# A change to a kernel

A Trainium2 kernel in raw Bass. Each change is traced through the code before it is run; then its result is given, and at the end why.

## The kernel

This version passes the check below. Parts that the changes do not touch are left out, as marked.

~~~python
from contextlib import ExitStack
import concourse.bass as bass
import numpy as np
from concourse import mybir
ALU = mybir.AluOpType
ACT = mybir.ActivationFunctionType
F32 = mybir.dt.float32
F32R = mybir.dt.float32r
F8 = mybir.dt.float8e5
I8 = mybir.dt.int8
I32 = mybir.dt.int32
P = 128
B, S, D = 8, 256, 1024
T = D // P
BW = T * S
HW = BW // 2
CW = BW // 4
HALF = T // 2
QUAD = 32
R0 = 32
R3 = 16
G = 8
TOP_LEVEL = 63.0
ROUND = 12582912.0
CANDS = 3
MASKS = 2
SLOTS = 2
CHUNKS = 3
STEEP = 2.0 ** 60
LAST_SPLIT = 5
UNITS = ((0, 0, HW), (0, HW, HW)) + tuple((b, 0, BW) for b in range(1, B - 1))\
    + ((B - 1, 0, LAST_SPLIT * S), (B - 1, LAST_SPLIT * S, BW - LAST_SPLIT * S))
ORDER = (0, 2, 1, 3, 4, 6, 5, 7)
AHEAD = (20, 28, 36, 43, 50, 57, 64, 64)
def build(nc, x, labels, adapters, thresholds, deltas, zeropoints, w0, a0, b0, w2, b3, a3, out):
    with ExitStack() as ctx:
        def sb(name, shape, dt):
            return ctx.enter_context(nc.sbuf_tensor(name, shape, dt))
        def ps(name, shape):
            return ctx.enter_context(nc.psum_tensor(name, shape, F32))
        def sem(name):
            return ctx.enter_context(nc.semaphore(name))
# ... lines 43 to 45 left out
        x_raw = sb("x_raw", [P, BW], F32)
        x_hi = sb("x_hi", [P, 2, BW], F32R)
        x_lo = sb("x_lo", [P, 2, BW], F32R)
        x2 = sb("x2", [P, SLOTS, BW], F32)
# ... lines 50 to 53 left out
        x3 = sb("x3", [P, BW], F32)
        a0_raw = sb("a0_raw", [P, T, R0], F32)
        b0_split = sb("b0_split", [P, D], F32R)
        low_split = sb("low_split", [P, 2, S], F32R)
        low_parts = sb("low_parts", [P, S], F32)
        b3_sb = sb("b3_sb", [P, T, QUAD], F32)
        bx_parts = sb("bx_parts", [P, S], F32)
        a3_raw = sb("a3_raw", [P, D], F32)
        a3_split = sb("a3_split", [P, D], F32R)
        bx_split = sb("bx_split", [P, S], F32R)
        ident = sb("ident", [P, P], F32)
# ... lines 65 to 77 left out
        not_bx_hi = sb("not_bx_hi", [P, 1], F32)
# ... lines 79 to 83 left out
        l3_ps = ps("l3_ps", [P, CW])
        bx_ps = ps("bx_ps", [P, CW])
# ... lines 86 to 98 left out
        ident_ready = sem("ident_ready")
# ... lines 100 to 103 left out
        marks_ready = sem("marks_ready")
# ... lines 105 to 110 left out
        x_split_done = sem("x_split_done")
        low_done = sem("low_done")
# ... lines 113 to 124 left out
        x2_done = sem("x2_done")
        l2_done = sem("l2_done")
        x3_done = sem("x3_done")
        a3_hi_done = sem("a3_hi_done")
        a3_split_done = sem("a3_split_done")
        bx_done = sem("bx_done")
        bx_parts_done = sem("bx_parts_done")
        bx_sum_done = sem("bx_sum_done")
        bx_hi_done = sem("bx_hi_done")
        bx_split_done = sem("bx_split_done")
        l3_done = sem("l3_done")
        out_done = sem("out_done")
        def units_of(b):
            return [u for u, unit in enumerate(UNITS) if unit[0] == b]
        def x2_count(b):
            return units_of(b)[-1] + 1
        def x2_unit(u):
            b, first, n = UNITS[u]
            return x2[:, b % SLOTS, first:first + n]
        def l2_bank(b, q):
            if b == B - 1:
                return l0_ps[:, q // 2, (q % 2) * CW:(q % 2 + 1) * CW]
            return l2_ps[:, q % 2, :]
        def l3_bank(b, q):
            if b == B - 1:
                return l0_ps[:, q // 2, (q % 2) * CW:(q % 2 + 1) * CW]
            return (l3_ps[:, :], l2_ps[:, 0, :], l2_ps[:, 1, :], bx_ps[:, :])[q]
        def w0_stage(n):
            return w2_sb[:, n // 2 % CHUNKS, n % 2, :]
        def w2_tile(b, o):
            if b == B - 1 and o >= T - 2:
                return x2[:, (B - 2) % SLOTS, (o % 2) * T * P:(o % 2 + 1) * T * P]
            return w2_sb[:, (4 * b + o // 2) % CHUNKS, o % 2, :]
        def x0_halves(u):
            b, first, n = UNITS[u]
            return 2 * b + (first + n + HW - 1) // HW
        def x_pieces(b, h):
            return 2 * b + h + 2
        def w0_pieces(n):
            return n + 2
        block = ctx.enter_context(nc.Block())
        @block.sync
        def _(sp):
            def load_x(b):
                for h in range(2):
                    cols = slice(h * HW, (h + 1) * HW)
                    sp.dma_start(x_raw[:, cols], x[b, :, cols]).then_inc(x_loaded[h], 16)
            def load_a0(b):
                label = sp.value_load(label_ids[0:1, b:b + 1], min_val=0, max_val=a0.shape[0] - 1)
                sp.dma_start(a0_raw[:, :, :].rearrange("p k r -> p (k r)"),
                             a0[bass.ds(label, 1)].rearrange("l p w -> p (l w)")).then_inc(a0_loaded, 16)
            def load_w0(n):
                if n >= 2 * CHUNKS:
                    sp.wait_ge(w0_split_done, w0_pieces(n - 2 * CHUNKS))
                sp.dma_start(w0_stage(n), w0[ORDER[n]]).then_inc(w0_loaded[n], 16)
            def adapter_of(b):
                return sp.value_load(adapter_ids[0:1, b:b + 1], min_val=0, max_val=b3.shape[0] - 1)
            def load_w2(b, q, adapter):
                c = 4 * b + q
                if b == B - 1 and q == 3:
                    sp.wait_ge(x3_done, 4 * (B - 1))
                    dst = x2[:, (B - 2) % SLOTS, :]
                else:
                    if c < CHUNKS:
                        sp.wait_ge(w0_split_done, w0_pieces((7, 3, 5)[q]))
                    else:
                        sp.wait_ge(l2_done, c - CHUNKS + 1)
                    dst = w2_sb[:, c % CHUNKS, :, :].rearrange("p o w -> p (o w)")
                sp.dma_start(dst, w2[bass.ds(adapter, 1), q].rearrange("l p o w -> p (l o) w")
                             .rearrange("p o w -> p (o w)")).then_inc(w2_loaded[q], 16)
            def load_adapter(b, adapter):
                if b == 0:
                    sp.wait_ge(b0_split_done, 1)
                else:
                    sp.wait_ge(bx_done, b)
                    sp.wait_ge(a3_split_done, b)
                sp.dma_start(b3_sb[:, :, :].rearrange("p k r -> p (k r)"),
                             b3[bass.ds(adapter, 1)].rearrange("l p w -> p (l w)")).then_inc(b3_loaded, 16)
                sp.dma_start(a3_raw[:, :], a3[bass.ds(adapter, 1)].rearrange("l r w -> r (l w)"))\
                  .then_inc(a3_loaded, 16)
            def load_batch(b):
                sp.wait_ge(x_split_done, x_pieces(b - 1, 1))
                sp.wait_ge(low_done, b)
                load_x(b)
                load_a0(b)
            def store(b, q):
                sp.wait_ge(out_done, b * 4 + q + 1)
                sp.dma_start(out[b, q], x3[:, q * CW:(q + 1) * CW]).then_inc(out_stored[q], 16)
            sp.dma_start(x_raw[:, 0:CW], x[0, :, 0:CW]).then_inc(x_quarter_loaded, 16)
            sp.dma_start(w0_stage(0)[:, 0:CW], w0[0, :, 0:CW]).then_inc(w0_half_loaded, 16)
            sp.dma_start(x_raw[:, CW:HW], x[0, :, CW:HW]).then_inc(x_loaded[0], 16)
            sp.dma_start(w0_stage(0)[:, CW:2 * CW], w0[0, :, CW:2 * CW]).then_inc(w0_loaded[0], 16)
            sp.dma_start(x_raw[:, HW:BW], x[0, :, HW:BW]).then_inc(x_loaded[1], 16)
            sp.dma_start(label_ids[:, :], labels.rearrange("(a n) -> a n", a=1)).then_inc(ids_loaded, 16)
            sp.dma_start(adapter_ids[:, :], adapters.rearrange("(a n) -> a n", a=1)).then_inc(ids_loaded, 16)
            load_w0(1)
            load_w0(2)
            sp.wait_ge(ids_loaded, 2 * 16)
            load_a0(0)
            for q in range(4):
                sp.dma_start(a3_raw[q * QUAD:(q + 1) * QUAD, :], b0).then_inc(b0_loaded, 16)
            for dst, src in ((thr, thresholds), (delta, deltas), (zp, zeropoints)):
                sp.dma_start(dst[:, :], src.rearrange("(a n) -> a n", a=1).to_broadcast([P, G]))\
                  .then_inc(params_loaded, 16)
            for n in range(3, T):
                load_w0(n)
            load_batch(1)
            adapter = adapter_of(0)
            for q in (1, 2, 0):
# ... lines 234 to 237 left out
            for s in range(1, B + 1):
                if s < B:
                    load_w2(s - 1, 3, adapter)
                if s < B:
                    adapter = adapter_of(s)
                    for q in range(3):
                        load_w2(s, q, adapter)
                        if q == 1 and s + 3 < B:
                            load_batch(s + 3)
                    load_adapter(s, adapter)
                if s == B - 1:
                    load_w2(s, 3, adapter)
                for q in range(4):
                    store(s - 1, q)
            for q in range(4):
                sp.wait_ge(out_stored[q], 16 * B)
        @block.gpsimd
        def _(pool):
            pool.memset(ident[:, :], 0.0).then_inc(ident_zeroed, 1)
            pool.wait_ge(ident_zeroed, 1)
            pool.affine_select(out=ident[:, :], in_=ident[:, :], compare_op=ALU.not_equal, fill=1.0,
                               base=0, pattern=[[-1, P]], channel_multiplier=1).then_inc(ident_ready, 1)
            pool.memset(low_sum[:, :], 0.0).then_inc(sums_zeroed, 1)
            pool.memset(bx_sum[:, :], 0.0).then_inc(sums_zeroed, 1)
            pool.wait_ge(sums_zeroed, 2)
            pool.wait_ge(fold_ready, 1)
            pool.tensor_copy(low_sum[:, 0:2 * QUAD].rearrange("p (q r) -> p q r", q=2),
                             fold[:, :].unsqueeze(1).to_broadcast([P, 2, QUAD])).then_inc(sums_ready, 1)
            pool.tensor_copy(low_sum[:, 3 * QUAD:4 * QUAD], fold[:, :]).then_inc(sums_ready, 1)
            pool.tensor_copy(bx_sum[:, 0:3 * R3].rearrange("p (q r) -> p q r", q=3),
                             fold[:, 0:R3].unsqueeze(1).to_broadcast([P, 3, R3])).then_inc(sums_ready, 1)
        @block.scalar
        def _(act):
            def split_w0(n):
                act.wait_ge(diag_added, n + 1)
                act.activation(w0_hi[:, ORDER[n], :], w0_stage(n), ACT.Copy).then_inc(w0_hi_done, 1)
            def split_first_w0(h):
                cols = slice(h * CW, (h + 1) * CW)
                if h == 0:
                    act.wait_ge(diag_added, 1)
                else:
                    act.wait_ge(w0_loaded[0], 16)
                act.activation(w0_hi[:, 0, cols], w0_stage(0)[:, cols], ACT.Copy).then_inc(w0_hi_done, 1)
            def split_first_x(h):
                cols = slice(h * CW, (h + 1) * CW)
                act.wait_ge((x_quarter_loaded, x_loaded[0])[h], 16)
                act.activation(x_hi[:, 0, cols], x_raw[:, cols], ACT.Copy).then_inc(x_hi_done, 1)
            def split_x(b, h):
                cols = slice(h * HW, (h + 1) * HW)
                act.wait_ge(x_loaded[h], (b + 1) * 16)
                if b > 1:
                    act.wait_ge(l0_done, 2 * (b - 1))
                act.activation(x_hi[:, b % 2, cols], x_raw[:, cols], ACT.Copy).then_inc(x_hi_done, 1)
            def split_batch(b):
                split_x(b, 0)
                split_x(b, 1)
            def drain_low(b):
                act.wait_ge(low_done, b + 1)
                if b > 0:
                    act.wait_ge(low_sum_done, b)
                act.activation(low_parts[:, :], bx_ps[:, 0:S], ACT.Copy).then_inc(low_parts_done, 1)
            def low_rank_hi(b):
                act.wait_ge(low_sum_done, b + 1)
                if b > 1:
                    act.wait_ge(l0_done, 2 * (b - 1))
                act.activation(low_split[:, b % 2, :], bx_ps[:, S:2 * S], ACT.Copy).then_inc(low_hi_done, 1)
            def drain_l0(b, h):
                act.wait_ge(l0_done, 2 * b + h + 1)
                if b >= SLOTS:
                    act.wait_ge(x3_done, 4 * (b - SLOTS) + 4)
                act.activation(x2[:, b % SLOTS, h * HW:(h + 1) * HW], l0_ps[:, h, :], ACT.Copy).then_inc(x0_done, 1)
            def split_a3(b):
                act.wait_ge(a3_loaded, (b + 1) * 16)
                if b > 0:
                    act.wait_ge(l3_done, 4 * b)
                act.activation(a3_split[:, :], a3_raw[:, :], ACT.Copy).then_inc(a3_hi_done, 1)
            def drain_bx(b):
                act.wait_ge(bx_done, b + 1)
                if b > 0:
                    act.wait_ge(bx_sum_done, b)
                act.activation(bx_parts[:, :], bx_ps[:, 0:S], ACT.Copy).then_inc(bx_parts_done, 1)
            def split_bx(b):
                act.wait_ge(bx_sum_done, b + 1)
                if b > 0:
                    act.wait_ge(l3_done, 4 * b)
                act.activation(bx_split[:, :], bx_ps[:, S:2 * S], ACT.Copy).then_inc(bx_hi_done, 1)
            def take_magnitude(u):
                b, first, n = UNITS[u]
                act.wait_ge(x0_done, x0_halves(u))
                if u > 0:
                    act.wait_ge(merged, (u - 1) * G + 1)
                    act.wait_ge(masked, u * (G - 1))
                act.activation(magnitude[:, 0:n], x2_unit(u), ACT.Abs).then_inc(mag_done, 1)
            def candidate(u, j):
                b, first, n = UNITS[u]
                c = u * G + j
                k = G - 1 - j
                if j == 0:
                    act.wait_ge(x0_done, x0_halves(u))
                if c >= CANDS:
                    act.wait_ge(merged, c - CANDS + 1)
                act.activation(cand[:, c % CANDS, 0:n], x2_unit(u), ACT.Identity, bias=ROUND,
                               scale=inv_delta[:, k:k + 1]).then_inc(rounded, 1)
            def test(u, j):
                n = UNITS[u][2]
                m = u * (G - 1) + j - 1
                k = G - 1 - j
                if m >= MASKS:
                    before, i = divmod(m - MASKS, G - 1)
                    act.wait_ge(merged, before * G + i + 2)
                act.activation(mask[:, m % MASKS, 0:n], magnitude[:, 0:n], ACT.Relu, bias=thr_bias[:, k:k + 1],
                               scale=STEEP, saturate=False).then_inc(masked, 1)
            def between(u, j):
                s = UNITS[u][0]
# ... lines 352 to 368 left out
                elif s < B - 1:
# ... lines 370 to 377 left out
                    if j == 7:
                        drain_bx(s - 1)
                        drain_l0(s + 1, 0)
                        split_bx(s - 1)
                        drain_l0(s + 1, 1)
                elif u == len(UNITS) - 2:
                    if j == 2:
                        split_a3(s - 1)
                else:
                    if j == 1:
                        drain_bx(s - 1)
                    if j == 3:
                        split_bx(s - 1)
            def quantise(u):
                candidate(u, 0)
                take_magnitude(u)
                candidate(u, 1)
                act.wait_ge(mag_done, u + 1)
                for j in range(1, G):
                    test(u, j)
                    if j + 1 < G:
                        candidate(u, j + 1)
                    between(u, j)
            act.wait_ge(ident_ready, 1)
            act.activation(table_warmup[:, :], ident[:, 0:1], ACT.Abs)
            for h in range(2):
                split_first_x(h)
                split_first_w0(h)
            split_x(0, 1)
            split_w0(1)
            split_w0(2)
            act.wait_ge(b0_loaded, 4 * 16)
            act.activation(b0_split[:, :], a3_raw[:, :], ACT.Copy, scale=0.5).then_inc(b0_hi_done, 1)
            for n in range(3, T):
                if n == 4:
                    drain_low(0)
                if n == 5:
                    low_rank_hi(0)
                split_w0(n)
            drain_l0(0, 0)
            act.wait_ge(param_step, 6)
            for u in range(len(UNITS)):
                quantise(u)
            split_a3(B - 1)
            drain_bx(B - 1)
            split_bx(B - 1)
        @block.vector
        def _(dve):
            def add_diag(n):
                o = ORDER[n]
                if n == 0:
                    dve.wait_ge(w0_half_loaded, 16)
                else:
                    dve.wait_ge(w0_loaded[n], 16)
                d = w0_stage(n)[:, o * P:(o + 1) * P]
                dve.tensor_tensor(d, d, ident[:, :], ALU.add).then_inc(diag_added, 1)
            def split_w0(n):
                o = ORDER[n]
                dve.wait_ge(w0_hi_done, w0_pieces(n))
                dve.tensor_tensor(w0_lo[:, o, :], w0_stage(n), w0_hi[:, o, :].bitcast(F32),
                                  ALU.subtract).then_inc(w0_split_done, 1)
            def split_first_w0(h):
                cols = slice(h * CW, (h + 1) * CW)
                dve.wait_ge(w0_hi_done, h + 1)
                dve.tensor_tensor(w0_lo[:, 0, cols], w0_stage(0)[:, cols], w0_hi[:, 0, cols].bitcast(F32),
                                  ALU.subtract).then_inc(w0_split_done, 1)
            def split_first_x(h):
                cols = slice(h * CW, (h + 1) * CW)
                dve.wait_ge(x_hi_done, h + 1)
                dve.tensor_tensor(x_lo[:, 0, cols], x_raw[:, cols], x_hi[:, 0, cols].bitcast(F32),
                                  ALU.subtract).then_inc(x_split_done, 1)
            def split_x(b, h):
                cols = slice(h * HW, (h + 1) * HW)
                dve.wait_ge(x_hi_done, x_pieces(b, h))
                dve.tensor_tensor(x_lo[:, b % 2, cols], x_raw[:, cols], x_hi[:, b % 2, cols].bitcast(F32),
                                  ALU.subtract).then_inc(x_split_done, 1)
            def split_batch(b):
                split_x(b, 0)
                split_x(b, 1)
            def low_rank_lo(b):
                rows = slice(3 * QUAD, 4 * QUAD)
                dve.wait_ge(low_hi_done, b + 1)
                dve.tensor_tensor(low_split[rows, b % 2, :], bx_ps[rows, S:2 * S], low_split[rows, b % 2, :].bitcast(F32),
                                  ALU.subtract).then_inc(low_split_done, 1)
            def split_a3(b):
                dve.wait_ge(a3_hi_done, b + 1)
                dve.scalar_tensor_tensor(a3_split[:, :], a3_split[:, :].bitcast(F32), not_a3_hi[:, 0:1], a3_raw[:, :],
                                         ALU.mult, ALU.add).then_inc(a3_split_done, 1)
            def split_bx(b):
                dve.wait_ge(bx_hi_done, b + 1)
                dve.scalar_tensor_tensor(bx_split[:, :], bx_split[:, :].bitcast(F32), not_bx_hi[:, 0:1], bx_ps[:, S:2 * S],
                                         ALU.mult, ALU.add).then_inc(bx_split_done, 1)
            def drain_l2(b, q):
                cols = slice(q * CW, (q + 1) * CW)
                if b > 0:
                    dve.wait_ge(out_stored[q], 16 * b)
                dve.wait_ge(l2_done, b * 4 + q + 1)
                dve.tensor_tensor(x3[:, cols], l2_bank(b, q), x2[:, b % SLOTS, cols], ALU.add).then_inc(x3_done, 1)
            def finish(b, q):
                cols = slice(q * CW, (q + 1) * CW)
                dve.wait_ge(l3_done, b * 4 + q + 1)
                dve.tensor_tensor(x3[:, cols], l3_bank(b, q), x3[:, cols], ALU.add).then_inc(out_done, 1)
            def scale(u, j):
                n = UNITS[u][2]
                c = u * G + j
                k = G - 1 - j
                t = cand[:, c % CANDS, 0:n]
                dve.wait_ge(rounded, c + 1)
                dve.tensor_scalar(t, t, -ROUND, delta[:, k:k + 1], ALU.add, ALU.mult).then_inc(scaled, 1)
            def clip(u, j):
                n = UNITS[u][2]
                c = u * G + j
                k = G - 1 - j
                t = cand[:, c % CANDS, 0:n]
                dve.wait_ge(scaled, c + 1)
                dve.tensor_scalar(t, t, lower[:, k:k + 1], upper[:, k:k + 1], ALU.max, ALU.min).then_inc(clipped, 1)
            def merge(u, j):
# ... lines 495 to 499 left out
                if j == 0:
                    dve.wait_ge(mag_done, u + 1)
                    if u > 0:
                        dve.wait_ge(x2_done, u)
                    dve.scalar_tensor_tensor(y, magnitude[:, 0:n], sorted_thr[:, G - 1:G], t, ALU.is_gt, ALU.mult)\
                        .then_inc(merged, 1)
# ... lines 506 to 510 left out
            def between(u, j):
# ... lines 512 to 536 left out
                        drain_l2(s - 1, 3)
                    if j == 7:
                        split_bx(s - 1)
                elif u == len(UNITS) - 2:
                    if j == 2:
                        split_a3(s - 1)
                    if j in (1, 3, 5, 7):
                        drain_l2(s - 1, j // 2)
                else:
                    if j == 3:
                        split_bx(s - 1)
            def quantise(u):
                scale(u, 0)
                clip(u, 0)
                for j in range(G):
                    if j + 1 < G:
                        scale(u, j + 1)
                    merge(u, j)
                    if j + 1 < G:
                        clip(u, j + 1)
                    between(u, j)
                dve.wait_ge(merged, (u + 1) * G)
                dve.tensor_tensor(x2_unit(u), x2_unit(u), quant[:, 0:UNITS[u][2]], ALU.add).then_inc(x2_done, 1)
                if 0 < UNITS[u][0] < B - 1:
                    for q in range(4):
                        finish(UNITS[u][0] - 1, q)
            dve.wait_ge(ident_ready, 1)
            for mark, low in ((not_bx_hi, slice(QUAD, 2 * QUAD)), (not_a3_hi, slice(R3, 2 * R3))):
                dve.tensor_reduce(mark[:, :], ident[:, low], mybir.AxisListType.X, ALU.add, negate=True)\
                   .then_inc(marks_ready, 1)
            dve.tensor_reduce(fold[:, :], ident[:, :].rearrange("p (g r) -> p r g", g=4),
                              mybir.AxisListType.X, ALU.add).then_inc(fold_ready, 1)
            split_first_x(0)
            add_diag(0)
            split_first_w0(0)
            split_first_x(1)
            split_first_w0(1)
            split_x(0, 1)
            add_diag(1)
            split_w0(1)
            add_diag(2)
            split_w0(2)
            rows = slice(QUAD, 2 * QUAD)
            dve.wait_ge(b0_hi_done, 1)
            dve.scalar_tensor_tensor(b0_split[rows, :], a3_raw[rows, :], 0.5,
                                     b0_split[rows, :].bitcast(F32), ALU.mult, ALU.subtract).then_inc(b0_split_done, 1)
            add_diag(3)
            for n in range(3, T):
                if n + 1 < T:
                    add_diag(n + 1)
                if n == 5:
                    low_rank_lo(0)
                split_w0(n)
            dve.wait_ge(params_loaded, 3 * 16)
            dve.max(sorted_thr[:, :], thr[:, :]).then_inc(param_step, 1)
            dve.reciprocal(inv_delta[:, :], delta[:, :]).then_inc(param_step, 1)
            dve.tensor_scalar(top[:, :], zp[:, :], -1.0, TOP_LEVEL, ALU.mult, ALU.add).then_inc(param_step, 1)
            dve.scalar_tensor_tensor(lower[:, :], zp[:, :], -1.0, delta[:, :], ALU.mult, ALU.mult)\
                .then_inc(param_step, 1)
            dve.wait_ge(param_step, 3)
            dve.tensor_tensor(upper[:, :], top[:, :], delta[:, :], ALU.mult).then_inc(param_step, 1)
            dve.tensor_scalar(thr_bias[:, :], sorted_thr[:, :], -STEEP, None, ALU.mult).then_inc(param_step, 1)
            dve.wait_ge(param_step, 6)
            dve.wait_ge(marks_ready, 2)
            for u in range(len(UNITS)):
                quantise(u)
# ... lines 603 to 606 left out
            for q in range(4):
                drain_l2(b, q)
            split_bx(b)
            for q in range(4):
                finish(b, q)
        @block.tensor
        def _(pe):
            def main0(b, o):
                h = o // HALF
                dst = l0_ps[:, h, (o % HALF) * S:(o % HALF + 1) * S]
                n = ORDER.index(o)
                if o == h * HALF and b > 0:
                    pe.wait_ge(x0_done, 2 * (b - 1) + h + 1)
                parts = ((0, 2), (2, 4), (4, 8)) if b == 0 and o == 0 else ((0, 4), (4, 8))
                for first, end in parts:
                    if b == 0 and o == 0:
                        pe.wait_ge(w0_hi_done, 1 if first < HALF else 2)
                        pe.wait_ge(x_split_done, (first + 2) // 2)
                    elif b == 0:
                        pe.wait_ge(w0_hi_done, w0_pieces(n))
                    elif o == 0:
                        pe.wait_ge(x_split_done, x_pieces(b, first // HALF))
                    for w, v in ((w0_hi, x_hi), (w0_hi, x_lo), (w0_lo, x_hi)):
                        if b == 0 and w is w0_lo:
                            pe.wait_ge(w0_split_done, w0_pieces(n) if o > 0 or first == HALF else 1)
                        for k in range(first, end):
                            nc.tensor.matmul(dst, w[:, o, k * P:(k + 1) * P], v[:, b % 2, k * S:(k + 1) * S],
                                             start=(o % 2 == 0 and v is x_hi and w is w0_hi and k == 0), stop=False)
            def close0(b, o):
                h = o // HALF
                dst = l0_ps[:, h, (o % HALF) * S:(o % HALF + 1) * S]
                if o == 0:
                    pe.wait_ge(low_split_done, b + 1)
                    if b == 0:
                        pe.wait_ge(b0_split_done, 1)
                last = nc.tensor.matmul(dst, b0_split[:, o * P:(o + 1) * P], low_split[:, b % 2, :], start=False,
                                        stop=(o % 2 == 1))
                if o in (HALF - 1, T - 1):
                    last.then_inc(l0_done, 1)
# ... lines 646 to 658 left out
            def sum_low(b):
                pe.wait_ge(sums_ready, 3)
                pe.wait_ge(low_parts_done, b + 1)
                nc.tensor.matmul(bx_ps[:, S:2 * S], low_sum[:, :], low_parts[:, :], start=True, stop=True)\
                  .then_inc(low_sum_done, 1)
            def tile0(n):
                b, i = divmod(n, T)
                o = ORDER[i]
                if i == 0 and 0 < b < 3:
                    low_rank0(b, 0)
                main0(b, o)
                if b > 2 or i >= HALF:
                    close0(b, o)
                else:
                    if b == 0 and i == 1:
                        low_rank0(b, 0)
                    if i == (2 if b == 0 else 1):
                        sum_low(b)
                    if i == HALF - 1:
                        for done in ORDER[:HALF]:
                            close0(b, done)
            def layer2(b, q):
                pe.wait_ge(w2_loaded[q], (b + 1) * 16)
                if q == 0:
                    pe.wait_ge(x2_done, x2_count(b))
                    if b > 0:
                        pe.wait_ge(out_done, 4 * b - 1)
                else:
                    if q > 1:
                        pe.wait_ge(x3_done, b * 4 + q - 1)
                for i in range(2):
                    o = 2 * q + i
                    for k in range(T):
                        last = nc.tensor.matmul(l2_bank(b, q)[:, i * S:(i + 1) * S], w2_tile(b, o)[:, k * P:(k + 1) * P],
                                                x2[:, b % SLOTS, k * S:(k + 1) * S], start=(k == 0), stop=(k == T - 1))
                last.then_inc(l2_done, 1)
            def last_layer2(half, quarters=range(4)):
                b = B - 1
                if half == 0:
                    pe.wait_ge(x0_done, 2 * B)
                pe.wait_ge(x2_done, x2_count(b) - 1 + half)
                for q in quarters:
                    if half == 0:
                        pe.wait_ge(w2_loaded[q], (b + 1) * 16)
                    for i in range(2):
                        o = 2 * q + i
                        for k in (range(LAST_SPLIT), range(LAST_SPLIT, T))[half]:
                            last = nc.tensor.matmul(l2_bank(b, q)[:, i * S:(i + 1) * S],
                                                    w2_tile(b, o)[:, k * P:(k + 1) * P],
                                                    x2[:, b % SLOTS, k * S:(k + 1) * S],
                                                    start=(i == 0 and k == 0), stop=(i == 1 and k == T - 1))
                    if half == 1:
                        last.then_inc(l2_done, 1)
            def low_rank3(b, q):
                if q == 0:
                    pe.wait_ge(b3_loaded, (b + 1) * 16)
                    pe.wait_ge(low_split_done, min(b + 4, B))
                    if b == B - 1:
                        pe.wait_ge(out_done, 4 * b)
                pe.wait_ge(x3_done, b * 4 + q + 1)
                for k in (2 * q, 2 * q + 1):
                    rows = slice(k % 4 * QUAD, (k % 4 + 1) * QUAD)
                    last = nc.tensor.matmul(bx_ps[rows, 0:S], b3_sb[:, k, :], x3[:, k * S:(k + 1) * S],
                                            start=(k < 4), stop=(k >= 4))
                if q == 3:
                    last.then_inc(bx_done, 1)
            def sum_bx(b):
                pe.wait_ge(bx_parts_done, b + 1)
                nc.tensor.matmul(bx_ps[:, S:2 * S], bx_sum[:, :], bx_parts[:, :], start=True, stop=True)\
                  .then_inc(bx_sum_done, 1)
            def layer3(b, q):
                if q == 0:
                    pe.wait_ge(bx_split_done, b + 1)
                    pe.wait_ge(a3_split_done, b + 1)
                for i in range(2):
                    o = 2 * q + i
                    last = nc.tensor.matmul(l3_bank(b, q)[:, i * S:(i + 1) * S], a3_split[:, o * P:(o + 1) * P],
                                            bx_split[:, :], start=True, stop=True)
                last.then_inc(l3_done, 1)
            for n in range(AHEAD[0]):
                tile0(n)
            for s in range(1, B - 1):
                for q in range(4):
# ... lines 742 to 756 left out
                            layer3(s - 1, q)
            for q in range(4):
                layer2(B - 2, q)
            for q in range(4):
                low_rank3(B - 2, q)
            last_layer2(0, (0,))
            sum_bx(B - 2)
            last_layer2(0, (1, 2, 3))
            for q in range(4):
                layer3(B - 2, q)
            last_layer2(1)
            for q in range(4):
                low_rank3(B - 1, q)
            sum_bx(B - 1)
            for q in range(4):
                layer3(B - 1, q)
def kernel(x, itok_B_0_2, condB_thresholds, condB_deltas, condB_zeropoints, itok_B_3_7, L0_cond_W,
           L0_cond_lora_A, L0_cond_lora_B_w, L2_cond_weight, L3_cond_A, L3_cond_B):
    import concourse.bacc as bacc
    from concourse.bass_utils import run_bass_kernel_spmd
    def tiles_of_weights(w):
        w = np.asarray(w)
        lead = w.shape[:-2]
        n = len(lead)
        w = w.reshape(*lead, T, P, T, P)
        return np.ascontiguousarray(w.transpose(*range(n), n, n + 3, n + 2, n + 1)).reshape(*lead, T, P, T * P)
    x = np.asarray(x)
    b3 = np.asarray(L3_cond_B).reshape(-1, R3, T, P).transpose(0, 3, 2, 1)
    b3 = np.concatenate([b3, np.zeros_like(b3)], axis=3)
    a3 = np.asarray(L3_cond_A).transpose(0, 2, 1)
    a3 = np.concatenate([a3] * 3 + [np.zeros_like(a3)] * 5, axis=1)
    arrays = {
        "x": x.reshape(B, S, T, P).transpose(0, 3, 2, 1).reshape(B, P, BW),
        "labels": np.asarray(itok_B_0_2),
        "adapters": np.asarray(itok_B_3_7),
        "thresholds": np.asarray(condB_thresholds),
        "deltas": np.asarray(condB_deltas),
        "zeropoints": np.asarray(condB_zeropoints),
        "w0": tiles_of_weights(L0_cond_W),
        "a0": np.asarray(L0_cond_lora_A).reshape(-1, T, P, R0).transpose(0, 2, 1, 3).reshape(-1, P, T * R0),
        "b0": np.asarray(L0_cond_lora_B_w).T,
        "w2": tiles_of_weights(L2_cond_weight).reshape(-1, 4, 2, P, T * P).transpose(0, 1, 3, 2, 4),
        "b3": b3.reshape(-1, P, T * QUAD),
        "a3": a3,
    }
    arrays = {name: np.ascontiguousarray(a) for name, a in arrays.items()}
    nc = bacc.Bacc("TRN2", target_bir_lowering=False, num_devices=1, dynamic_dma_scratch_size=1024)
    args = [nc.dram_tensor(name, a.shape, mybir.dt.from_np(a.dtype), kind="ExternalInput").ap()
            for name, a in arrays.items()]
    out = nc.dram_tensor("out", (B, 4, P, CW), F32, kind="ExternalOutput").ap()
    build(nc, *args, out)
    got = run_bass_kernel_spmd(nc, [arrays], core_ids=[0]).results[0]["out"]
    return np.ascontiguousarray(got.reshape(B, 4, P, 2, S).transpose(0, 4, 1, 3, 2)).reshape(B, S, D)
~~~

## The check

Each version is built for the chip and then run in the instruction-level simulator with its race detector on. The run must end, and the outputs must be finite and agree with the reference within bounds. A version can fail by a data race, a semaphore race, a deadlock, NaN or inf, wrong values, a read of memory that it has not written, or a refusal by the build. The simulator fills memory that was never written with NaN and refuses most reads of bytes that still belong to an earlier tile.

## Change 1, to the kernel above

~~~diff
--- before.py
+++ after.py
@@ -27,11 +27,14 @@
 SLOTS = 2
 CHUNKS = 3
 STEEP = 2.0 ** 60
-LAST_SPLIT = 5
+PARTS = (0, 4, 6, 8)
+WARM = 14
+LAST_ORDER = (0, 3, 1, 2)
 UNITS = ((0, 0, HW), (0, HW, HW)) + tuple((b, 0, BW) for b in range(1, B - 1))\
-    + ((B - 1, 0, LAST_SPLIT * S), (B - 1, LAST_SPLIT * S, BW - LAST_SPLIT * S))
+    + tuple((B - 1, first * S, (end - first) * S) for first, end in zip(PARTS, PARTS[1:]))
+LAST = len(UNITS) - len(PARTS) + 1
 ORDER = (0, 2, 1, 3, 4, 6, 5, 7)
-AHEAD = (20, 28, 36, 43, 50, 57, 64, 64)
+AHEAD = (21, 28, 36, 43, 50, 57, 64, 64)
 def build(nc, x, labels, adapters, thresholds, deltas, zeropoints, w0, a0, b0, w2, b3, a3, out):
     with ExitStack() as ctx:
         def sb(name, shape, dt):
@@ -56,7 +59,7 @@
         b0_split = sb("b0_split", [P, D], F32R)
         low_split = sb("low_split", [P, 2, S], F32R)
         low_parts = sb("low_parts", [P, S], F32)
-        b3_sb = sb("b3_sb", [P, T, QUAD], F32)
+        b3_sb = sb("b3_sb", [P, T, 2 * QUAD], F32)
         bx_parts = sb("bx_parts", [P, S], F32)
         a3_raw = sb("a3_raw", [P, D], F32)
         a3_split = sb("a3_split", [P, D], F32R)
@@ -134,6 +137,7 @@
         bx_split_done = sem("bx_split_done")
         l3_done = sem("l3_done")
         out_done = sem("out_done")
+        last_out_done = sem("last_out_done")
         def units_of(b):
             return [u for u, unit in enumerate(UNITS) if unit[0] == b]
         def x2_count(b):
@@ -149,11 +153,13 @@
             if b == B - 1:
                 return l0_ps[:, q // 2, (q % 2) * CW:(q % 2 + 1) * CW]
             return (l3_ps[:, :], l2_ps[:, 0, :], l2_ps[:, 1, :], bx_ps[:, :])[q]
+        def bx_whole(b):
+            return bx_ps[:, S:2 * S] if b < B - 1 else bx_ps[:, 0:S]
         def w0_stage(n):
             return w2_sb[:, n // 2 % CHUNKS, n % 2, :]
         def w2_tile(b, o):
             if b == B - 1 and o >= T - 2:
-                return x2[:, (B - 2) % SLOTS, (o % 2) * T * P:(o % 2 + 1) * T * P]
+                return x_raw[:, (o % 2) * T * P:(o % 2 + 1) * T * P]
             return w2_sb[:, (4 * b + o // 2) % CHUNKS, o % 2, :]
         def x0_halves(u):
             b, first, n = UNITS[u]
@@ -182,8 +188,9 @@
             def load_w2(b, q, adapter):
                 c = 4 * b + q
                 if b == B - 1 and q == 3:
-                    sp.wait_ge(x3_done, 4 * (B - 1))
-                    dst = x2[:, (B - 2) % SLOTS, :]
+                    sp.wait_ge(x_split_done, x_pieces(b, 1))
+                    sp.wait_ge(low_done, B)
+                    dst = x_raw[:, :]
                 else:
                     if c < CHUNKS:
                         sp.wait_ge(w0_split_done, w0_pieces((7, 3, 5)[q]))
@@ -208,7 +215,12 @@
                 load_x(b)
                 load_a0(b)
             def store(b, q):
-                sp.wait_ge(out_done, b * 4 + q + 1)
+                if b < B - 1:
+                    sp.wait_ge(out_done, b * 4 + q + 1)
+                elif q == 3:
+                    sp.wait_ge(last_out_done, 1)
+                else:
+                    sp.wait_ge(out_done, b * 4 + q + 1)
                 sp.dma_start(out[b, q], x3[:, q * CW:(q + 1) * CW]).then_inc(out_stored[q], 16)
             sp.dma_start(x_raw[:, 0:CW], x[0, :, 0:CW]).then_inc(x_quarter_loaded, 16)
             sp.dma_start(w0_stage(0)[:, 0:CW], w0[0, :, 0:CW]).then_inc(w0_half_loaded, 16)
@@ -217,17 +229,18 @@
             sp.dma_start(x_raw[:, HW:BW], x[0, :, HW:BW]).then_inc(x_loaded[1], 16)
             sp.dma_start(label_ids[:, :], labels.rearrange("(a n) -> a n", a=1)).then_inc(ids_loaded, 16)
             sp.dma_start(adapter_ids[:, :], adapters.rearrange("(a n) -> a n", a=1)).then_inc(ids_loaded, 16)
-            load_w0(1)
-            load_w0(2)
+            for n in range(1, 5):
+                load_w0(n)
             sp.wait_ge(ids_loaded, 2 * 16)
             load_a0(0)
             for q in range(4):
                 sp.dma_start(a3_raw[q * QUAD:(q + 1) * QUAD, :], b0).then_inc(b0_loaded, 16)
+            load_w0(5)
             for dst, src in ((thr, thresholds), (delta, deltas), (zp, zeropoints)):
                 sp.dma_start(dst[:, :], src.rearrange("(a n) -> a n", a=1).to_broadcast([P, G]))\
                   .then_inc(params_loaded, 16)
-            for n in range(3, T):
-                load_w0(n)
+            load_w0(6)
+            load_w0(7)
             load_batch(1)
             adapter = adapter_of(0)
             for q in (1, 2, 0):
@@ -244,10 +257,10 @@
                         load_w2(s, q, adapter)
                         if q == 1 and s + 3 < B:
                             load_batch(s + 3)
+                    if s == B - 1:
+                        load_w2(s, 3, adapter)
                     load_adapter(s, adapter)
-                if s == B - 1:
-                    load_w2(s, 3, adapter)
-                for q in range(4):
+                for q in range(4) if s < B else LAST_ORDER:
                     store(s - 1, q)
             for q in range(4):
                 sp.wait_ge(out_stored[q], 16 * B)
@@ -317,10 +330,13 @@
                     act.wait_ge(bx_sum_done, b)
                 act.activation(bx_parts[:, :], bx_ps[:, 0:S], ACT.Copy).then_inc(bx_parts_done, 1)
             def split_bx(b):
-                act.wait_ge(bx_sum_done, b + 1)
+                if b < B - 1:
+                    act.wait_ge(bx_sum_done, b + 1)
+                else:
+                    act.wait_ge(bx_done, b + 1)
                 if b > 0:
                     act.wait_ge(l3_done, 4 * b)
-                act.activation(bx_split[:, :], bx_ps[:, S:2 * S], ACT.Copy).then_inc(bx_hi_done, 1)
+                act.activation(bx_split[:, :], bx_whole(b), ACT.Copy).then_inc(bx_hi_done, 1)
             def take_magnitude(u):
                 b, first, n = UNITS[u]
                 act.wait_ge(x0_done, x0_halves(u))
@@ -379,14 +395,17 @@
                         drain_bx(s - 1)
                         drain_l0(s + 1, 0)
                         split_bx(s - 1)
-                        drain_l0(s + 1, 1)
-                elif u == len(UNITS) - 2:
+                        if s + 1 < B - 1:
+                            drain_l0(s + 1, 1)
+                elif u == LAST:
                     if j == 2:
                         split_a3(s - 1)
-                else:
-                    if j == 1:
+                    if j == 3:
+                        drain_l0(s, 1)
+                elif u == LAST + 2:
+                    if j == 5:
                         drain_bx(s - 1)
-                    if j == 3:
+                    if j == 6:
                         split_bx(s - 1)
             def quantise(u):
                 candidate(u, 0)
@@ -404,23 +423,23 @@
                 split_first_x(h)
                 split_first_w0(h)
             split_x(0, 1)
-            split_w0(1)
-            split_w0(2)
+            for n in range(1, 5):
+                split_w0(n)
+            drain_low(0)
             act.wait_ge(b0_loaded, 4 * 16)
             act.activation(b0_split[:, :], a3_raw[:, :], ACT.Copy, scale=0.5).then_inc(b0_hi_done, 1)
-            for n in range(3, T):
-                if n == 4:
-                    drain_low(0)
-                if n == 5:
-                    low_rank_hi(0)
-                split_w0(n)
+            split_w0(5)
+            low_rank_hi(0)
+            split_w0(6)
+            split_w0(7)
             drain_l0(0, 0)
             act.wait_ge(param_step, 6)
             for u in range(len(UNITS)):
                 quantise(u)
             split_a3(B - 1)
-            drain_bx(B - 1)
             split_bx(B - 1)
+            act.wait_ge(l3_done, 4 * (B - 1) + LAST_ORDER.index(3) + 1)
+            act.activation(x3[:, 3 * CW:4 * CW], l3_bank(B - 1, 3), ACT.Copy).then_inc(last_out_done, 1)
         @block.vector
         def _(dve):
             def add_diag(n):
@@ -465,7 +484,7 @@
                                          ALU.mult, ALU.add).then_inc(a3_split_done, 1)
             def split_bx(b):
                 dve.wait_ge(bx_hi_done, b + 1)
-                dve.scalar_tensor_tensor(bx_split[:, :], bx_split[:, :].bitcast(F32), not_bx_hi[:, 0:1], bx_ps[:, S:2 * S],
+                dve.scalar_tensor_tensor(bx_split[:, :], bx_split[:, :].bitcast(F32), not_bx_hi[:, 0:1], bx_whole(b),
                                          ALU.mult, ALU.add).then_inc(bx_split_done, 1)
             def drain_l2(b, q):
                 cols = slice(q * CW, (q + 1) * CW)
@@ -475,7 +494,7 @@
                 dve.tensor_tensor(x3[:, cols], l2_bank(b, q), x2[:, b % SLOTS, cols], ALU.add).then_inc(x3_done, 1)
             def finish(b, q):
                 cols = slice(q * CW, (q + 1) * CW)
-                dve.wait_ge(l3_done, b * 4 + q + 1)
+                dve.wait_ge(l3_done, b * 4 + (q if b < B - 1 else LAST_ORDER.index(q)) + 1)
                 dve.tensor_tensor(x3[:, cols], l3_bank(b, q), x3[:, cols], ALU.add).then_inc(out_done, 1)
             def scale(u, j):
                 n = UNITS[u][2]
@@ -537,13 +556,16 @@
                         drain_l2(s - 1, 3)
                     if j == 7:
                         split_bx(s - 1)
-                elif u == len(UNITS) - 2:
+                elif u == LAST:
                     if j == 2:
                         split_a3(s - 1)
-                    if j in (1, 3, 5, 7):
-                        drain_l2(s - 1, j // 2)
-                else:
-                    if j == 3:
+                    if j in (3, 5):
+                        drain_l2(s - 1, j // 4)
+                elif u == LAST + 1:
+                    if j in (0, 3):
+                        drain_l2(s - 1, 2 + j // 3)
+                else:
+                    if j == 7:
                         split_bx(s - 1)
             def quantise(u):
                 scale(u, 0)
@@ -562,8 +584,8 @@
                         finish(UNITS[u][0] - 1, q)
             dve.wait_ge(ident_ready, 1)
             for mark, low in ((not_bx_hi, slice(QUAD, 2 * QUAD)), (not_a3_hi, slice(R3, 2 * R3))):
-                dve.tensor_reduce(mark[:, :], ident[:, low], mybir.AxisListType.X, ALU.add, negate=True)\
-                   .then_inc(marks_ready, 1)
+                dve.tensor_reduce(mark[:, :], ident[:, :].rearrange("p (g c) -> p g c", g=2)[:, :, low],
+                                  mybir.AxisListType.XY, ALU.add, negate=True).then_inc(marks_ready, 1)
             dve.tensor_reduce(fold[:, :], ident[:, :].rearrange("p (g r) -> p r g", g=4),
                               mybir.AxisListType.X, ALU.add).then_inc(fold_ready, 1)
             split_first_x(0)
@@ -571,31 +593,35 @@
             split_first_w0(0)
             split_first_x(1)
             split_first_w0(1)
+            add_diag(1)
             split_x(0, 1)
-            add_diag(1)
+            add_diag(2)
             split_w0(1)
-            add_diag(2)
+            add_diag(3)
             split_w0(2)
+            add_diag(4)
+            split_w0(3)
+            split_w0(4)
+            add_diag(5)
             rows = slice(QUAD, 2 * QUAD)
             dve.wait_ge(b0_hi_done, 1)
             dve.scalar_tensor_tensor(b0_split[rows, :], a3_raw[rows, :], 0.5,
                                      b0_split[rows, :].bitcast(F32), ALU.mult, ALU.subtract).then_inc(b0_split_done, 1)
-            add_diag(3)
-            for n in range(3, T):
-                if n + 1 < T:
-                    add_diag(n + 1)
-                if n == 5:
-                    low_rank_lo(0)
-                split_w0(n)
             dve.wait_ge(params_loaded, 3 * 16)
             dve.max(sorted_thr[:, :], thr[:, :]).then_inc(param_step, 1)
             dve.reciprocal(inv_delta[:, :], delta[:, :]).then_inc(param_step, 1)
             dve.tensor_scalar(top[:, :], zp[:, :], -1.0, TOP_LEVEL, ALU.mult, ALU.add).then_inc(param_step, 1)
             dve.scalar_tensor_tensor(lower[:, :], zp[:, :], -1.0, delta[:, :], ALU.mult, ALU.mult)\
                 .then_inc(param_step, 1)
+            add_diag(6)
+            split_w0(5)
             dve.wait_ge(param_step, 3)
             dve.tensor_tensor(upper[:, :], top[:, :], delta[:, :], ALU.mult).then_inc(param_step, 1)
             dve.tensor_scalar(thr_bias[:, :], sorted_thr[:, :], -STEEP, None, ALU.mult).then_inc(param_step, 1)
+            low_rank_lo(0)
+            add_diag(7)
+            split_w0(6)
+            split_w0(7)
             dve.wait_ge(param_step, 6)
             dve.wait_ge(marks_ready, 2)
             for u in range(len(UNITS)):
@@ -607,8 +633,9 @@
             for q in range(4):
                 drain_l2(b, q)
             split_bx(b)
-            for q in range(4):
-                finish(b, q)
+            for q in LAST_ORDER:
+                if q != 3:
+                    finish(b, q)
         @block.tensor
         def _(pe):
             def main0(b, o):
@@ -692,22 +719,22 @@
                         last = nc.tensor.matmul(l2_bank(b, q)[:, i * S:(i + 1) * S], w2_tile(b, o)[:, k * P:(k + 1) * P],
                                                 x2[:, b % SLOTS, k * S:(k + 1) * S], start=(k == 0), stop=(k == T - 1))
                 last.then_inc(l2_done, 1)
-            def last_layer2(half, quarters=range(4)):
+            def last_layer2(part, quarters=range(4)):
                 b = B - 1
-                if half == 0:
+                if part == 0:
                     pe.wait_ge(x0_done, 2 * B)
-                pe.wait_ge(x2_done, x2_count(b) - 1 + half)
+                pe.wait_ge(x2_done, LAST + part + 1)
                 for q in quarters:
-                    if half == 0:
+                    if part == 0:
                         pe.wait_ge(w2_loaded[q], (b + 1) * 16)
                     for i in range(2):
                         o = 2 * q + i
-                        for k in (range(LAST_SPLIT), range(LAST_SPLIT, T))[half]:
+                        for k in range(PARTS[part], PARTS[part + 1]):
                             last = nc.tensor.matmul(l2_bank(b, q)[:, i * S:(i + 1) * S],
                                                     w2_tile(b, o)[:, k * P:(k + 1) * P],
                                                     x2[:, b % SLOTS, k * S:(k + 1) * S],
                                                     start=(i == 0 and k == 0), stop=(i == 1 and k == T - 1))
-                    if half == 1:
+                    if part == len(PARTS) - 2:
                         last.then_inc(l2_done, 1)
             def low_rank3(b, q):
                 if q == 0:
@@ -716,10 +743,12 @@
                     if b == B - 1:
                         pe.wait_ge(out_done, 4 * b)
                 pe.wait_ge(x3_done, b * 4 + q + 1)
+                n = 4 if b < B - 1 else 2
+                w = P // n
                 for k in (2 * q, 2 * q + 1):
-                    rows = slice(k % 4 * QUAD, (k % 4 + 1) * QUAD)
-                    last = nc.tensor.matmul(bx_ps[rows, 0:S], b3_sb[:, k, :], x3[:, k * S:(k + 1) * S],
-                                            start=(k < 4), stop=(k >= 4))
+                    rows = slice(k % n * w, (k % n + 1) * w)
+                    last = nc.tensor.matmul(bx_ps[rows, 0:S], b3_sb[:, k, 0:w], x3[:, k * S:(k + 1) * S],
+                                            start=(k < n), stop=(k >= T - n))
                 if q == 3:
                     last.then_inc(bx_done, 1)
             def sum_bx(b):
@@ -730,11 +759,15 @@
                 if q == 0:
                     pe.wait_ge(bx_split_done, b + 1)
                     pe.wait_ge(a3_split_done, b + 1)
+                on_x3 = b == B - 1 and q == 3
                 for i in range(2):
                     o = 2 * q + i
                     last = nc.tensor.matmul(l3_bank(b, q)[:, i * S:(i + 1) * S], a3_split[:, o * P:(o + 1) * P],
-                                            bx_split[:, :], start=True, stop=True)
+                                            bx_split[:, :], start=not on_x3, stop=not on_x3 or i == 1)
                 last.then_inc(l3_done, 1)
+            pe.wait_ge(ident_ready, 1)
+            for i in range(WARM):
+                nc.tensor.matmul(l3_ps[:, 0:P], ident[:, :], ident[:, :], start=True, stop=True)
             for n in range(AHEAD[0]):
                 tile0(n)
             for s in range(1, B - 1):
@@ -757,18 +790,21 @@
                             layer3(s - 1, q)
             for q in range(4):
                 layer2(B - 2, q)
+            last_layer2(0)
             for q in range(4):
                 low_rank3(B - 2, q)
-            last_layer2(0, (0,))
+            last_layer2(1, (0,))
             sum_bx(B - 2)
-            last_layer2(0, (1, 2, 3))
+            last_layer2(1, (1, 2, 3))
             for q in range(4):
                 layer3(B - 2, q)
-            last_layer2(1)
+            last_layer2(2)
             for q in range(4):
                 low_rank3(B - 1, q)
-            sum_bx(B - 1)
-            for q in range(4):
+            for i in range(2):
+                nc.tensor.matmul(l3_bank(B - 1, 3)[:, i * S:(i + 1) * S], ident[:, :],
+                                 x3[:, (T - 2 + i) * S:(T - 1 + i) * S], start=(i == 0), stop=False)
+            for q in LAST_ORDER:
                 layer3(B - 1, q)
 def kernel(x, itok_B_0_2, condB_thresholds, condB_deltas, condB_zeropoints, itok_B_3_7, L0_cond_W,
            L0_cond_lora_A, L0_cond_lora_B_w, L2_cond_weight, L3_cond_A, L3_cond_B):
@@ -782,9 +818,9 @@
         return np.ascontiguousarray(w.transpose(*range(n), n, n + 3, n + 2, n + 1)).reshape(*lead, T, P, T * P)
     x = np.asarray(x)
     b3 = np.asarray(L3_cond_B).reshape(-1, R3, T, P).transpose(0, 3, 2, 1)
-    b3 = np.concatenate([b3, np.zeros_like(b3)], axis=3)
+    b3 = np.concatenate([b3] * 3 + [np.zeros_like(b3)], axis=3)
     a3 = np.asarray(L3_cond_A).transpose(0, 2, 1)
-    a3 = np.concatenate([a3] * 3 + [np.zeros_like(a3)] * 5, axis=1)
+    a3 = np.concatenate(([a3] * 3 + [np.zeros_like(a3)]) * 2, axis=1)
     arrays = {
         "x": x.reshape(B, S, T, P).transpose(0, 3, 2, 1).reshape(B, P, BW),
         "labels": np.asarray(itok_B_0_2),
@@ -796,7 +832,7 @@
         "a0": np.asarray(L0_cond_lora_A).reshape(-1, T, P, R0).transpose(0, 2, 1, 3).reshape(-1, P, T * R0),
         "b0": np.asarray(L0_cond_lora_B_w).T,
         "w2": tiles_of_weights(L2_cond_weight).reshape(-1, 4, 2, P, T * P).transpose(0, 1, 3, 2, 4),
-        "b3": b3.reshape(-1, P, T * QUAD),
+        "b3": b3.reshape(-1, P, T * 2 * QUAD),
         "a3": a3,
     }
     arrays = {name: np.ascontiguousarray(a) for name, a in arrays.items()}
~~~

### Trace

**Step 1, the hunks in order.**
- Constants: `PARTS=(0,4,6,8)`, `WARM=14`, `LAST_ORDER=(0,3,1,2)`. `UNITS` gains one entry, `LAST` is new, and `AHEAD[0]` goes from 20 to 21.
- `b3_sb` widens to [P,8,64]; semaphore `last_out_done` and helper `bx_whole` are added.
- `w2_tile` and `load_w2(7,3)` move from an x2 slot to `x_raw`, with new waits. This load is now issued before `load_adapter(7)`.
- `store` of batch 7 is reordered, and its q=3 waits on `last_out_done`.
- Startup order changes on SP, ACT and DVE (w0 stages, b0, params, low rank).
- ACT: `drain_l0(7,1)` moves to unit LAST. `drain_bx(6)` and `split_bx(6)` move to LAST+2, and `drain_bx(7)` goes. A final copy from `l3_bank(7,3)` to x3 is added.
- DVE: marks are reduced over XY, `drain_l2(6,*)` is spread over two units, and `finish(7,3)` goes.
- PE: warm-up matmuls, three-part `last_layer2`, 64-row `low_rank3(7)`, identity matmuls, no `sum_bx(7)`.
- Host: b3 and a3 are replicated.

**Step 2, unit numbers.** b=0 has units 0 and 1, b=1..6 have 2..7, and b=7 has 8, 9, 10 with (first,n) = (0,1024), (1024,512), (1536,512). `LAST = 11-4+1 = 8`. `x0_halves` gives 15, 16, 16. `last_layer2(part)` waits `x2_done` 9, 10, 11, which matches k 0..3, 4..5, 6..7.

**Step 3, startup: does any engine wait in a circle?** DVE issues diag 1, x split 3, diag 2, w0 split 1, diag 3, split 2, diag 4, splits 3 and 4, diag 5, then waits `b0_hi_done`. ACT issues w0 1..4 (needing `diag_added` 2..5), then `drain_low(0)`, then b0. `low_done` comes from PE at tile 1, which needs only `w0_pieces(1)=3` of both w0 semaphores, plus the unseen waits of `low_rank0`. ACT `split_w0(5)` needs `diag_added` 6, issued before DVE's b0 wait. ACT `low_rank_hi(0)` needs `low_sum_done`, from PE tile 2, needing pieces 4. ACT stage 6 needs diag 6 (`diag_added` 7), which DVE issues ahead of `split_w0(5)`. `low_rank_lo(0)` follows, then diag 7, splits 6 and 7. SP's `load_w0(6)` waits `w0_split_done` 2 and `load_w0(7)` waits 3; the params are loaded before both. No circle appears, and each counter is still raised in the order its waits assume. `w0_stage(6)` reuses slot 0 only after both pieces of stage 0 are split.

**Step 4, `AHEAD[0]=21`.** Tile 20 is b=2, i=4, o=4, so PE waits `x0_done >= 4`, which is `drain_l0(1,1)`. `candidate(2,0)` on ACT also waits 4, so that drain is issued in units 0 or 1. It needs `l0_done` 4, raised at tile 15. `layer2(0,0)` waits for `x2_done` 2 anyway, so PE delays no layer-2 work that unit 1 could need. The lines of `between` and of the PE loop are left out and stay unjudged.

**Step 5, warm-up.** `pe.wait_ge(ident_ready, 1)` guards the fp32 `ident` read. `l3_ps[:, 0:P]` is later written by PE with `start=True` before DVE reads it. Nothing reads the warm-up result.

**Step 6, `x_raw` as the weights of o=6,7.** Its readers are the ACT and DVE splits and, by the `load_batch` waits, the low-rank matmuls. `x_pieces(7,1)=17` equals all splits (3+14), and `low_done` 8 covers PE. 2·8·128 = 2048 columns fit exactly. Would SP block? Its order is `load_w2(7,2)` on `l2_done` 28, then q=3, then `load_adapter(7)` on `bx_done` 7. PE now needs `w2_loaded[3]` 128 in `last_layer2(0)` before it gives `bx_done` 7. With the load still behind `load_adapter(7)` this would hang; `if s == B - 1: load_w2(s, 3, adapter)` stands before it.

**Step 7, the moved drain.** `drain_l0(7,1)` is issued at u=8, j=3, needing `l0_done` 16 and `x3_done` 24. Unit 8 touches x2 columns 0..1023 only and the drain writes 1024..2047. `candidate(9,0)` waits 16. `last_layer2(0)` waits `x0_done` 16 before it overwrites `l0_ps`.

**Step 8, units 8 to 10 against PE.** DVE drains q=0,1 at u=8 j=3,5 and q=2,3 at u=9 j=0,3. `layer2(6,3)` needs `x3_done` 26, given in unit 8. PE `last_layer2(0)` needs unit 8 only. `low_rank3(6,3)` needs `x3_done` 28 from unit 9, j=3. `last_layer2(1,(0,))` needs unit 9 complete; `sum_bx(6)` needs ACT's `drain_bx` at u=10, j=5; `split_bx(6)` follows on ACT at j=6 and on DVE at j=7. DVE's merge of j=7 needs ACT's test 7, which follows ACT `split_bx(6)`, whose `bx_sum_done` 7 needs only the PE work above. `layer3(6,*)` then runs, and `last_layer2(2)` waits for unit 10. The chain ends.

**Step 9, accumulation over three parts.** Each q has its own 2 KiB bank of `l0_ps`. `start=(i == 0 and k == 0)` clears bits once, in part 0; i=1, k=0 finds them clear and overwrites, as the Trainium skill's PSUM page states. No other matmul starts in those banks before part 2 ends.

**Step 10, b3 duplicates for b<7.** `b3_sb[:, k, 0:32]` now holds b3 twice, so rows 16..31 of each quadrant are no longer zero. Does that double the sum? `bx_sum` is built from `fold[:, 0:R3]`, whose ones lie at p%32<16, so those rows meet zeros. Rows 48..127 of the sum stay 0, so a3's second copy adds 0.

**Step 11, b=7.** With n=2, w=64, k even goes to rows 0..63 and k odd to 64..127; `start=(k < 2)` clears separate quadrants, and `stop=(k >= 6)` closes both. Each half holds bx, bx, bx, 0. The marks are -1 at p%64 in 32..63 (bx) and 16..31 (a3), giving hi·hi, hi·lo and lo·hi in both halves; contraction over 128 rows sums even and odd k. ACT waits `bx_done` 8, DVE waits `bx_hi_done` 8, and both read 0:S. The three-dimensional view [P,2,32] reduced over XY gives one value per partition.

**Step 12, the tail.** The identity matmuls write `l3_bank(7,3)`, also `l2_bank(7,3)`. Is it drained? `low_rank3(7,3)` waited `x3_done` 32. i=0 clears the bank, i=1 overwrites, and `layer3(7,3)` with `start=False` adds. `l3_done` becomes 29 (q0), 30 (q3), 31 (q1), 32 (q2). ACT waits 28+1+1=30; finish waits 29, 31, 32. ACT writes x3 quarter 3 after PE's last reads of it, since matmuls complete in order. `out_done` reaches 29, 30, 31 for q=0,1,2, as `store` expects; q=3 has its own semaphore. ACT and DVE read different banks. Mixing fp32 and fp32r matmuls in one bank is a point on which the Trainium skill does not say; both add fp32 results in PSUM.

**Step 13, space.** `b3_sb` grows by 1 KiB per partition. Several dtypes are left out, so no total can be formed.

**Step 14, weighing.** No fault followed from the printed lines. The riskiest new access is ACT's overwrite of x3 quarter 3, closed by `act.wait_ge(l3_done, 4 * (B - 1) + LAST_ORDER.index(3) + 1)`. Next is the SP/PE circle over `w2_loaded[3]`, closed by the moved load. The residue lies in unseen `between` lines and space. The forecast is a pass.

Verdict before the run: it passes the check (chance of passing: 84 in 100).

### Result

The version passed the check. It also gave the right result on a Trainium2 chip.

## Why change 1 passed

A near version deadlocked:

~~~text
DeadlockException: Deadlock detected!
simulate(): machine quiescent with 38 timeline(s) still parked — deadlock:
  Core 0: PE waits for SP, SP waits for PE.
  Core 0: PE is stuck at I-4784 (Matmult, kernel.py:732): w2_loaded3 (Sem119) is 112 and must be >= 128. SP I-622 (DMACopy, kernel.py:199) would add 16, but comes 6 instructions after I-606, where SP is stuck.
  Core 0: SP is stuck at I-606 (EventSe
~~~

From that version to this one:

~~~diff
--- before.py
+++ after.py
@@ -160,5 +160,5 @@
         def w2_tile(b, o):
             if b == B - 1 and o >= T - 2:
-                return x2[:, (B - 2) % SLOTS, (o % 2) * T * P:(o % 2 + 1) * T * P]
+                return x_raw[:, (o % 2) * T * P:(o % 2 + 1) * T * P]
             return w2_sb[:, (4 * b + o // 2) % CHUNKS, o % 2, :]
         def x0_halves(u):
@@ -189,6 +189,7 @@
                 c = 4 * b + q
                 if b == B - 1 and q == 3:
-                    sp.wait_ge(x3_done, 4 * (B - 1))
-                    dst = x2[:, (B - 2) % SLOTS, :]
+                    sp.wait_ge(x_split_done, x_pieces(b, 1))
+                    sp.wait_ge(low_done, B)
+                    dst = x_raw[:, :]
                 else:
                     if c < CHUNKS:
@@ -257,7 +258,7 @@
                         if q == 1 and s + 3 < B:
                             load_batch(s + 3)
+                    if s == B - 1:
+                        load_w2(s, 3, adapter)
                     load_adapter(s, adapter)
-                if s == B - 1:
-                    load_w2(s, 3, adapter)
                 for q in range(4) if s < B else LAST_ORDER:
                     store(s - 1, q)
~~~

The easiest place to break was `last_layer2(0)`, now issued before `low_rank3(6, q)`. Its quarter 3 waits `w2_loaded[3]` >= (7+1)·16 = 128. The passing code issues `load_w2(s, 3, adapter)` under `if s == B - 1:` ahead of `load_adapter(s, adapter)`.

In the near version that load stood behind `load_adapter(7)`, whose first wait is `sp.wait_ge(bx_done, b)` with b=7. The seventh `bx_done` comes from `low_rank3(6, 3)`, which PE issues after `last_layer2(0)`. The message shows the circle: PE stuck at I-4784 with `w2_loaded3` at 112, and SP's DMACopy I-622 six instructions behind I-606. The cut message does not name I-606's semaphore; it is likely the `bx_done` wait.

The early load also needs waits that do not depend on `last_layer2(0)`. It has `x_split_done` >= 17 and `low_done` >= 8, both from layer-0 work, and its target `x_raw` is free by then. The old wait, `x3_done` >= 28, is met by the DVE drain at unit 9, j=3. By the printed code it closes no circle either, only comes later (not run). So the order of the two loads decides.

The rule comes from the code and the message: a queue that stands at a wait issues nothing behind it.

The trace in hindsight. The forecast was right. Step 6 decided it: it named the same hang, "With the load still behind `load_adapter(7)` this would hang", and closed it with the moved line. Recounted: 128 for `w2_loaded[3]`, 17 split pieces (3+14), `l2_done` 28, `x3_done` 24, 26 and 28, units 8 to 10, and `l3_done` 29 to 32 with ACT's wait at 30.

Steps 3 and 4 rest partly on left-out lines (`low_rank0`, `between`, the PE loop), as does step 6's claim that `low_done` covers PE's reads of `x_raw`. The pass settles those for the checker, along with space in step 13 and the fp32 with fp32r mix in step 12. The separately reported right result on a chip supports the mix there too.

To carry over. When matmuls that wait for a load are moved ahead of the work that raises another semaphore, check that the loading queue does not stand at a wait on that semaphore before it issues the load.
